# A change to a kernel

A Trainium2 kernel in raw Bass for eight cores. Each change is traced through the code before it is run; then its result is given, and at the end why.

## The inputs

From the reference program:

~~~python
kernel_name = 'mk_seq_preln_d1_jaxref_1024_0b9fb0'
def setup_inputs(seed: int = 0):
    np.random.seed(seed)
    _w = jnp.asarray
    def _L0_attn_setup():
        import jax, jax.numpy as jnp
        import numpy as np
        D_MODEL = 1024
        NUM_HEADS = 16
        HEAD_DIM = D_MODEL // NUM_HEADS
        BATCH = 4
        SEQ = 2048
        def circulant(x, c, b):
            d = c.shape[0]
            y = jnp.fft.irfft(jnp.fft.rfft(x, axis=-1) * jnp.fft.rfft(c), n=d, axis=-1)
            return y + b
        key = jax.random.key(seed)
        ks = jax.random.split(key, 9)
        scale = 1.0 / np.sqrt(D_MODEL)
        inp = {'x': jax.random.normal(ks[0], (BATCH, SEQ, D_MODEL), dtype=jnp.float32), 'wq_c': jax.random.normal(ks[1], (D_MODEL,), dtype=jnp.float32) * scale, 'wq_b': jnp.zeros((D_MODEL,), dtype=jnp.float32), 'wk_c': jax.random.normal(ks[2], (D_MODEL,), dtype=jnp.float32) * scale, 'wk_b': jnp.zeros((D_MODEL,), dtype=jnp.float32), 'wv_c': jax.random.normal(ks[3], (D_MODEL,), dtype=jnp.float32) * scale, 'wv_b': jnp.zeros((D_MODEL,), dtype=jnp.float32), 'wo_c': jax.random.normal(ks[4], (D_MODEL,), dtype=jnp.float32) * scale, 'wo_b': jnp.zeros((D_MODEL,), dtype=jnp.float32)}
        return inp
    _L0_attn_in = _L0_attn_setup()
    def _L0_ffn_setup():
        import jax, jax.numpy as jnp
        import numpy as np
        B, S, D = (1, 2048, 1024)
        E, K, F = (8, 2, 1408)
        NS = 2
        SCALE = 2.5
        def _swiglu_mlp(x, wg, wu, wd):
            return jax.nn.silu(x @ wg) * (x @ wu) @ wd
        key = jax.random.key(seed)
        ks = jax.random.split(key, 8)
        s = 0.02
        return {'hidden_states': jax.random.normal(ks[0], (B, S, D), jnp.float32), 'gate_w': jax.random.normal(ks[1], (E, D), jnp.float32) * s, 'w_gate': jax.random.normal(ks[2], (E, D, F), jnp.float32) * s, 'w_up': jax.random.normal(ks[3], (E, D, F), jnp.float32) * s, 'w_down': jax.random.normal(ks[4], (E, F, D), jnp.float32) * s, 'sw_gate': jax.random.normal(ks[5], (D, F * NS), jnp.float32) * s, 'sw_up': jax.random.normal(ks[6], (D, F * NS), jnp.float32) * s, 'sw_down': jax.random.normal(ks[7], (F * NS, D), jnp.float32) * s}
    _L0_ffn_in = _L0_ffn_setup()
    _d = {
        "L0_attn_x": _L0_attn_in["x"],
        "L0_attn_wq_c": _L0_attn_in["wq_c"],
        "L0_attn_wq_b": _L0_attn_in["wq_b"],
        "L0_attn_wk_c": _L0_attn_in["wk_c"],
        "L0_attn_wk_b": _L0_attn_in["wk_b"],
        "L0_attn_wv_c": _L0_attn_in["wv_c"],
        "L0_attn_wv_b": _L0_attn_in["wv_b"],
        "L0_attn_wo_c": _L0_attn_in["wo_c"],
        "L0_attn_wo_b": _L0_attn_in["wo_b"],
        "L0_ffn_gate_w": _L0_ffn_in["gate_w"],
        "L0_ffn_w_gate": _L0_ffn_in["w_gate"],
        "L0_ffn_w_up": _L0_ffn_in["w_up"],
        "L0_ffn_w_down": _L0_ffn_in["w_down"],
        "L0_ffn_sw_gate": _L0_ffn_in["sw_gate"],
        "L0_ffn_sw_up": _L0_ffn_in["sw_up"],
        "L0_ffn_sw_down": _L0_ffn_in["sw_down"],
    }
    _x0 = _d["L0_attn_x"]
    _d["L0_attn_x"] = jax.random.normal(jax.random.fold_in(jax.random.key(seed), 1), (4, 4096, 1024), dtype=_x0.dtype)
    del _x0
    return _d
~~~

## The kernel

This version passes the check below. Parts that the changes do not touch are left out, as marked.

~~~python
import numpy as np
from contextlib import ExitStack
import concourse.bass as bass
import concourse.mybir as mybir
from concourse.bass_utils import run_bass_kernel_spmd
F32 = mybir.dt.float32
BF16 = mybir.dt.bfloat16
I32 = mybir.dt.int32
AF = mybir.ActivationFunctionType
ALU = mybir.AluOpType
AX = mybir.AxisListType
SEQ, OWN, D = 4096, 2048, 1024
NDT = 8
NH, HD, NPAIR = 16, 64, 8
NTF, NTO = 32, 16
NCH = 4
NKC = 8
E, F, FS = 8, 1408, 2816
EPS = 1e-5
NFT, NFS = 11, 22
BLK = 256
NBLK = OWN * 2 // BLK + E - 1
NSLOT = NBLK * BLK
NPR = (NFT + 1) // 2
UA, UR = 0, 2 * NFS
UB = UR + NPR * NBLK
DA, DR = 0, 16
DB = DR + 4 * NBLK
SPC = 32
SPP = SPC * NCH
NSTEP = SPP * NPAIR
NPT = 6
NQK = NCH + NKC
NJOB = NQK + 8
NMM = NQK * NDT + 32 * NDT
V_COST = 0.32
JOB_STEPS = 120
def mms_through(u):
    cost = (NQK * NDT + 32 * NDT * V_COST) * min(1.0, (u + 1) / JOB_STEPS)
    if cost < NQK * NDT:
        return int(cost)
    return min(NMM, NQK * NDT + int((cost - NQK * NDT) / V_COST + 0.01))
def mm_job(m):
    if m < NQK * NDT:
        return m // NDT, m % NDT
    m -= NQK * NDT
    return NQK + m // (4 * NDT), m % (4 * NDT)
def jobs_through(u):
    m = mms_through(u)
    return m // NDT if m < NQK * NDT else NQK + (m - NQK * NDT) // (4 * NDT)
def oproj_job(T, dh):
    c = T // 4
    return (0, 12, 24, 32)[c] + 2 * (T % 4) + dh
def transpose_job(T):
    c = T // 4
    return (8, 20, 40, 44)[c] + T % 4
def oproj_through(at):
    return max(0, min(64, (64 * (at - 13) + 17) // 18))
def build_program():
    nc = bass.Bass("TRN2", target_bir_lowering=False)
    xf = nc.dram_tensor("xf", [SEQ, D], F32, kind="ExternalInput").ap()
    cq = nc.dram_tensor("cq", [D, D], F32, kind="ExternalInput").ap()
    ck = nc.dram_tensor("ck", [D, D], F32, kind="ExternalInput").ap()
    cv = nc.dram_tensor("cv", [D, D], F32, kind="ExternalInput").ap()
    co = nc.dram_tensor("co", [D, D], F32, kind="ExternalInput").ap()
    bT = nc.dram_tensor("bT", [128, 4 * NDT], F32, kind="ExternalInput").ap()
    bvR = nc.dram_tensor("bvR", [128, D], F32, kind="ExternalInput").ap()
    boR = nc.dram_tensor("boR", [128, D], F32, kind="ExternalInput").ap()
    gwT = nc.dram_tensor("gwT", [D, E], F32, kind="ExternalInput").ap()
    wg = nc.dram_tensor("wg", [E, D, F], F32, kind="ExternalInput").ap()
    wu = nc.dram_tensor("wu", [E, D, F], F32, kind="ExternalInput").ap()
    wd = nc.dram_tensor("wd", [E, F, D], F32, kind="ExternalInput").ap()
    swg = nc.dram_tensor("swg", [D, FS], F32, kind="ExternalInput").ap()
    swu = nc.dram_tensor("swu", [D, FS], F32, kind="ExternalInput").ap()
    swd = nc.dram_tensor("swd", [FS, D], F32, kind="ExternalInput").ap()
    out = nc.dram_tensor("out", [OWN, D], F32, kind="ExternalOutput").ap()
    x1s = nc.dram_tensor("x1s", [NTO, 128, D], F32, kind="Internal").ap()
    wgb = nc.dram_tensor("wgb", [E * 128, NDT * F], BF16, kind="Internal").ap()
    wub = nc.dram_tensor("wub", [E * 128, NDT * F], BF16, kind="Internal").ap()
    wdb = nc.dram_tensor("wdb", [E * 128, NFT * D], BF16, kind="Internal").ap()
    xsd = nc.dram_tensor("xsd", [NSLOT, D], BF16, kind="Internal").ap()
    ysd = nc.dram_tensor("ysd", [NSLOT, D], BF16, kind="Internal").ap()
    xr = xf.rearrange("(t p) d -> t p d", p=128)
    outr = out.rearrange("(t p) d -> t p d", p=128)
    with ExitStack() as ctx:
        En = ctx.enter_context
        def sem(name):
            return En(nc.semaphore(name))
        consts = En(nc.sbuf_tensor("consts", [128, 8], F32))
        C_EPS = consts[:, 0:1]
        C_NHALF = consts[:, 1:2]
        C_M12 = consts[:, 4:5]
        identB = En(nc.sbuf_tensor("identB", [128, 128], BF16))
        umat = En(nc.sbuf_tensor("umat", [128, 128], BF16))
        ones = En(nc.sbuf_tensor("ones", [128, 128], BF16))
        biasT = En(nc.sbuf_tensor("biasT", [128, 4 * NDT], F32))
        bv_sb = En(nc.sbuf_tensor("bv_sb", [128, D], F32))
        gw_sb = En(nc.sbuf_tensor("gw_sb", [128, NDT, E], BF16))
        m_ssq = En(nc.sbuf_tensor("m_ssq", [128, NTF], F32))
        m_rstd = En(nc.sbuf_tensor("m_rstd", [128, NTF], F32))
        bst = En(nc.sbuf_tensor("bst", [128, NTF, 12], F32))
        m_mv = En(nc.sbuf_tensor("m_mv", [128, NTF, 2], F32))
        m_negms = En(nc.sbuf_tensor("m_negms", [128, NTF], F32))
        gs_sb = En(nc.sbuf_tensor("gs_sb", [128, 2, 512], BF16))
        tab = En(nc.sbuf_tensor("tab", [128, 441], F32))
# ... lines 106 to 110 left out
        widx = En(nc.sbuf_tensor("widx", [128, NBLK], I32))
        sloti = En(nc.sbuf_tensor("sloti", [128, 2, NTO], I32))
        rt_w1 = En(nc.sbuf_tensor("rt_w1", [128, NTO], F32))
        rt_w2 = En(nc.sbuf_tensor("rt_w2", [128, NTO], F32))
        def at(name, shape, dtype, offset):
            return nc.alloc_sbuf_tensor_at(name, shape, dtype, offset=offset)
        OUT_AT, XN_AT, S2_AT, TOP_AT = 28640, 61408, 126944, 212960
        outT = at("outT", [128, NPAIR, OWN], BF16, OUT_AT)
        xnT = at("xnT", [128, NDT, SEQ], BF16, XN_AT)
        xst = at("xst", [128, 8, D], F32, OUT_AT)
        xnst = at("xnst", [128, 4, D], BF16, TOP_AT)
        zt = at("zt", [128, D], BF16, TOP_AT + 8192)
        tabi = at("tabi", [128, 441], I32, TOP_AT + 10240)
        with ExitStack() as c1:
            cc = c1.enter_context
            psT = [cc(nc.psum_tensor(f"psT{i}", [128, D], BF16)) for i in range(2)]
        with ExitStack() as c2:
# ... lines 128 to 134 left out
            PT = at("PT", [128, NPT, 1024], BF16, S2_AT + 61440)
            osb = at("osb", [128, 2, 1024], F32, S2_AT + 73728)
            invl = at("invl", [128, 2, 512], F32, S2_AT + 81920)
            psS = [cc(nc.psum_tensor(f"psS{i}", [128, 1024], F32)) for i in range(2)]
            psO = cc(nc.psum_tensor("psO", [128, 1024], F32))
            psP = [cc(nc.psum_tensor(f"psP{i}", [128, 512], F32)) for i in range(2)]
# ... lines 141 to 144 left out
        E_AT = XN_AT
# ... lines 146 to 150 left out
        SET_AT = [XN_AT + 32768, XN_AT + 32768 + 67584]
# ... lines 152 to 154 left out
        WS_AT = [S2_AT, SET_AT[1]]
# ... lines 156 to 158 left out
        WD_AT = [[SET_AT[0], S2_AT + 61440], [SET_AT[0], SET_AT[0] + 22528]]
# ... lines 160 to 163 left out
        C_AT = SET_AT[0] + 45056
# ... lines 165 to 167 left out
        R_AT = SET_AT[0] + 22528
# ... lines 169 to 185 left out
        with ExitStack() as c5:
            cc = c5.enter_context
            psGU = [cc(nc.psum_tensor(f"psGU{i}", [128, 512], F32)) for i in range(4)]
            psD = [cc(nc.psum_tensor(f"psD{i}", [128, 512], F32)) for i in range(2)]
            psX = [cc(nc.psum_tensor(f"psX{i}", [128, 512], F32)) for i in range(2)]
        psXb = [psX[i][:].bitcast(BF16) for i in range(2)]
        s_init = sem("init")
        s_const = sem("const")
        s_bias, s_gw, s_bv = sem("bias"), sem("gw"), sem("bv")
        s_xA = [sem(f"xA{i}") for i in range(8)]
        s_bn, s_mv, s_astat, s_neg = sem("bn"), sem("mv"), sem("astat"), sem("neg")
        s_xn, s_xnTp, s_xnTe = sem("xn"), sem("xnTp"), sem("xnTe")
        s_qk0, s_v0, s_qk0E, s_v0E = sem("qk0"), sem("v0"), sem("qk0E"), sem("v0E")
        s_wq = [sem(f"wq{i}") for i in range(2)]
        s_wk = [sem(f"wk{i}") for i in range(2)]
        s_wv = [sem(f"wv{i}") for i in range(2)]
        s_proj, s_projE = sem("proj"), sem("projE")
        s_qk, s_exp, s_pv, s_pvA = sem("qk"), sem("exp"), sem("pv"), sem("pvA")
        s_cpA, s_cpB, s_rec, s_norm = sem("cpA"), sem("cpB"), sem("rec"), sem("norm")
        s_wo, s_bo, s_stg, s_z, s_tab = sem("wo"), sem("bo"), sem("stg"), sem("z"), sem("tab")
        s_xo = [sem(f"xo{i}") for i in range(2)]
        s_xb, s_job, s_jobE = sem("xb"), sem("job"), sem("jobE")
        s_x1st = [sem(f"x1st{i}") for i in range(2)]
        s_bn2, s_mv2, s_rs2, s_neg2, s_xn2 = sem("bn2"), sem("mv2"), sem("rs2"), sem("neg2"), sem("xn2")
# ... lines 210 to 231 left out
        N_NORM = 2 * NCH * NPAIR
        def ws_level(h, q):
            return 16 * (q // 2 + 1 + h * (6 - q % 2))
        def sync_program(sp):
            for t in range(NTF):
# ... lines 237 to 243 left out
            def load_xo(c):
                sp.dma_start(out=xo[c % 2][:],
                             in_=xr[4 * c:4 * c + 4].rearrange("t p d -> p t d")).then_inc(s_xo[c % 2], 16)
            sp.wait_ge(s_proj, NJOB * (NPAIR - 1))
            sp.wait_ge(s_z, 16)
            load_xo(0)
# ... lines 250 to 261 left out
            def load_x1a(d):
                sp.dma_start(out=x1a[:, d % 4, :],
                             in_=x1s[d % 8, :, (d // 8) * 512:(d // 8 + 1) * 512]).then_inc(s_x1aL[d % 4], 16)
            def load_xs(j):
                sp.dma_start(out=xsN[j % 2][:],
                             in_=xsd[BLK * j:BLK * (j + 1), :].rearrange("(s p) d -> p s d", p=128)
                             ).then_inc(s_xs[j % 2], 16)
# ... lines 269 to 294 left out
            def load_ob(T):
                sp.dma_start(out=obuf[:, T % 3, :], in_=x1s[T]).then_inc(s_obL[T % 3], 16)
# ... lines 297 to 310 left out
            sp.wait_ge(s_obS[2], 32)
            sp.wait_ge(s_oB, 256)
        def gpsimd_program(gp):
            gp.memset(consts[:, 0:1], EPS)
            gp.memset(consts[:, 1:2], -0.5)
            gp.memset(consts[:, 2:3], 1.0 / D)
            gp.memset(consts[:, 4:5], -12.0)
            gp.memset(identB[:], 0.0).then_inc(s_init, 1)
            gp.wait_ge(s_init, 1)
            gp.affine_select(out=identB[:], in_=identB[:], compare_op=ALU.not_equal, fill=1.0,
                             base=0, pattern=[[-1, 128]], channel_multiplier=1).then_inc(s_init, 1)
            def load_pair(p):
                b, cols = p % 2, slice(128 * p, 128 * (p + 1))
                gp.dma_start(out=ckp[b][:], in_=ck.rearrange("(t p) n -> p t n", p=128)[:, :, cols]
                             ).then_inc(s_wk[b], 16)
                gp.dma_start(out=cvp[b][:], in_=cv.rearrange("(t p) n -> p t n", p=128)[:, :, cols]
                             ).then_inc(s_wv[b], 16)
                gp.dma_start(out=cqp[b][:], in_=cq.rearrange("(t p) n -> p t n", p=128)[:, :, cols]
                             ).then_inc(s_wq[b], 16)
            gp.dma_start(out=biasT[:], in_=bT).then_inc(s_bias, 16)
# ... lines 331 to 336 left out
            gp.memset(ones[:], 1.0)
            gp.memset(Vp[0][:, :, 64:128], 1.0).then_inc(s_const, 1)
            gp.memset(Vp[1][:, :, 64:128], 1.0).then_inc(s_const, 1)
            gp.dma_start(out=gw_sb[:], in_=gwT.rearrange("(t p) e -> p t e", p=128)).then_inc(s_gw, 16)
            gp.memset(zt[:], 0.0)
# ... lines 342 to 352 left out
            def stage(e):
                rows = slice(128 * e, 128 * (e + 1))
                gp.dma_start(out=wgb[rows, :].rearrange("p (t f) -> p t f", f=F),
                             in_=wg[e].rearrange("(t p) f -> p t f", p=128)).then_inc(s_stg, 16)
                gp.dma_start(out=wub[rows, :].rearrange("p (t f) -> p t f", f=F),
                             in_=wu[e].rearrange("(t p) f -> p t f", p=128)).then_inc(s_stg, 16)
                gp.dma_start(out=wdb[rows, :].rearrange("p (t d) -> p t d", d=D),
                             in_=wd[e].rearrange("(t p) d -> p t d", p=128)).then_inc(s_stg, 16)
            gp.wait_ge(s_xn, NTF - 4)
            load_pair(1)
            for p in range(2, NPAIR):
                if p == 2:
                    gp.wait_ge(s_qk0, NQK)
                    gp.wait_ge(s_v0, 8)
                else:
                    gp.wait_ge(s_proj, NJOB * (p - 2))
                load_pair(p)
                for e in ((0,), (1,), (2,), (3, 4), (5,), (6, 7))[p - 2]:
                    stage(e)
            def load_ws(h, q):
                cols = slice(256 * q, 256 * (q + 1))
                gp.dma_start(out=wgS[h][q % 2][:], in_=swg.rearrange("(t p) f -> p t f", p=128)[:, :, cols]
                             ).then_inc(s_wgS[q % 2], 16)
                gp.dma_start(out=wuS[h][q % 2][:], in_=swu.rearrange("(t p) f -> p t f", p=128)[:, :, cols]
                             ).then_inc(s_wuS[q % 2], 16)
            def load_wdS(h, dh):
                gp.dma_start(out=wdS[h][dh][:],
                             in_=swd.rearrange("(t p) d -> p t d", p=128)[:, :, dh * 512:(dh + 1) * 512]
                             ).then_inc(s_wdS[dh], 16)
            gp.wait_ge(s_proj, NJOB * (NPAIR - 1))
            gp.wait_ge(s_projE, NJOB * (NPAIR - 1))
            gp.dma_start(out=bv_sb[:], in_=boR).then_inc(s_bo, 16)
            gp.dma_start(out=co_sb[:], in_=co.rearrange("(t p) n -> p t n", p=128)).then_inc(s_wo, 16)
            gp.wait_ge(s_pv, SPP * (NPAIR - 1))
            load_ws(0, 0)
            load_ws(0, 1)
# ... lines 389 to 395 left out
            def scatter(i):
                T, k = i // 2, i % 2
                gp.indirect_dma_start(out=xsd[:, :],
                                      out_offset=bass.IndirectOffsetOnAxis(ap=sloti[:, k, T:T + 1], axis=0),
                                      in_=xn2n[:, T, :], in_offset=None).then_inc(s_sc, 16)
# ... lines 401 to 418 left out
            def gather_w(dst, src, j):
                return gp.indirect_dma_start(out=dst[:], out_offset=None, in_=src[:, :],
                                             in_offset=bass.IndirectOffsetOnAxis(ap=widx[:, j:j + 1], axis=0))
# ... lines 422 to 452 left out
            for q in range(2, NFT):
                gp.wait_ge(s_gu, 2 * (UB + 4 * (q - 1)))
                load_ws(1, q)
                for n in range(2 * (q - 2), min(NTO, 2 * (q - 1))):
                    T = (n + 8) % NTO
# ... lines 458 to 465 left out
        def tensor_program(pe):
            pe.wait_ge(s_init, 2)
            def project_first(n):
                pe.wait_ge(s_xnTe, 4 * (n + 1))
                if n == 0:
                    pe.wait_ge(s_wk[0], 16)
                    pe.wait_ge(s_wv[0], 16)
                    pe.wait_ge(s_wq[0], 16)
                i = n + min(n, NCH)
                for j, w in ((i, ckp[0]), (i + 1, cqp[0])):
                    if j == i + 1 and n >= NCH:
                        break
                    if j >= 2:
                        pe.wait_ge(s_qk0E, j - 1)
                    for dt in range(NDT):
                        mm = pe.matmul(psP[j % 2][:], w[:, dt, :], xnT[:, dt, n * 512:(n + 1) * 512],
                                       start=(dt == 0), stop=(dt == NDT - 1))
                    mm.then_inc(s_qk0, 1)
                if n >= 2:
                    pe.wait_ge(s_v0E, n - 1)
                for k in range(4):
                    for dt in range(NDT):
                        mm = pe.matmul(psO[:, (n % 2) * 512 + k * 128:(n % 2) * 512 + (k + 1) * 128],
                                       xnT[:, dt, (4 * n + k) * 128:(4 * n + k + 1) * 128],
                                       cvp[0][:, dt, :], start=(dt == 0), stop=(dt == NDT - 1))
                mm.then_inc(s_v0, 1)
            for t in range(NTF):
# ... lines 493 to 496 left out
                    mm = pe.transpose(psT[t % 2][:, dt * 128:(dt + 1) * 128],
                                      xnst[:, t % 4, dt * 128:(dt + 1) * 128], identB[:])
                mm.then_inc(s_xnTp, 1)
                if t >= 5 and t % 4 == 1:
                    project_first((t - 5) // 4)
            project_first(NKC - 1)
            def project(p, m):
                j, i = mm_job(m)
                b, pj = p % 2, psP[j % 2]
                q = NJOB * (p - 1) + j
                if m == 0:
                    pe.wait_ge(s_wq[b], 16 * (p // 2 + 1))
                    pe.wait_ge(s_wk[b], 16 * (p // 2 + 1))
                    pe.wait_ge(s_wv[b], 16 * (p // 2 + 1))
                if i == 0 and q >= 2:
                    pe.wait_ge(s_projE, q - 1)
                if j < NQK:
                    w, n = (cqp[b], j) if j < NCH else (ckp[b], j - NCH)
                    mm = pe.matmul(pj[:], w[:, i, :], xnT[:, i, n * 512:(n + 1) * 512],
                                   start=(i == 0), stop=(i == NDT - 1))
                else:
                    k, dt = i // NDT, i % NDT
                    kt = 4 * (j - NQK) + k
                    mm = pe.matmul(pj[:, k * 128:(k + 1) * 128], xnT[:, dt, kt * 128:(kt + 1) * 128],
                                   cvp[b][:, dt, :], start=(dt == 0), stop=(dt == NDT - 1))
                if i == (NDT if j < NQK else 4 * NDT) - 1:
                    mm.then_inc(s_proj, 1)
            def scores(g):
                p, u = g // SPP, g % SPP
                c, kt, b = u // SPC, u % SPC, p % 2
                if u == 0 and p == 0:
                    pe.wait_ge(s_qk0E, NQK)
                    pe.wait_ge(s_v0E, 8)
                elif u == 0:
                    pe.wait_ge(s_projE, NJOB * p)
                if g >= 2:
                    pe.wait_ge(s_exp, g - 1)
                for h in range(2):
                    rows = slice(64 * h, 64 * (h + 1))
                    mm = pe.matmul(psS[g % 2][:, h * 512:(h + 1) * 512],
                                   KTp[b][rows, kt * 128:(kt + 1) * 128],
                                   QTp[b][rows, c * 512:(c + 1) * 512],
                                   start=True, stop=True, tile_position=(64 * h, 0))
                mm.then_inc(s_qk, 1)
            def values(g):
                k, kt, b = g // SPC, g % SPC, (g // SPP) % 2
                pe.wait_ge(s_exp, g + 1)
                if kt == 0 and k:
                    pe.wait_ge(s_cpA, k)
                mm = pe.matmul(psO[:, 0:512], Vp[b][:, kt, 0:128], PT[:, g % NPT, 0:512],
                               start=(kt == 0), stop=(kt == SPC - 1))
                if kt == SPC - 1:
                    mm.then_inc(s_pvA, 1)
                if kt == 0 and k:
                    pe.wait_ge(s_cpB, k)
                pe.matmul(psO[:, 512:1024], Vp[b][:, kt, 64:192], PT[:, g % NPT, 512:1024],
                          start=(kt == 0), stop=(kt == SPC - 1)).then_inc(s_pv, 1)
            def oproj(c, m):
                T, dh, dt = 4 * c + m // 16, m // 8 % 2, m % 8
                n = oproj_job(T, dh)
                if m == 0:
                    pe.wait_ge(s_norm, 2 * (NCH * (NPAIR - 1) + c + 1))
                    pe.wait_ge(s_wo, 16)
                if dt == 0:
                    if n < 2:
                        pe.wait_ge(s_projE, NJOB * (NPAIR - 1))
                    else:
                        pe.wait_ge(s_jobE, n - 1)
                mm = pe.matmul(psX[n % 2][:], outT[:, dt, T * 128:(T + 1) * 128],
                               co_sb[:, dt, dh * 512:(dh + 1) * 512],
                               start=(dt == 0), stop=(dt == NDT - 1))
                if dt == NDT - 1:
                    mm.then_inc(s_job, 1)
            def turn(T):
                n = transpose_job(T)
                pe.wait_ge(s_xn2, T + 1)
                pe.wait_ge(s_jobE, n - 1)
                for dt in range(NDT):
                    mm = pe.transpose(psXb[n % 2][:, dt * 128:(dt + 1) * 128],
                                      xn2n[:, T, dt * 128:(dt + 1) * 128], identB[:])
                mm.then_inc(s_job, 1)
            scores(0)
            scores(1)
            for g in range(NSTEP):
                if g + 2 < NSTEP:
                    scores(g + 2)
                if g:
                    values(g - 1)
                p, u = g // SPP, g % SPP
                if p + 1 < NPAIR:
                    for m in range(mms_through(u - 1) if u else 0, mms_through(u)):
                        project(p + 1, m)
                else:
                    k, at = u // SPC, u % SPC
                    if k >= 2 and at in (8, 10, 12, 13):
                        turn(4 * (k - 2) + (8, 10, 12, 13).index(at))
                    if k >= 1:
                        for m in range(oproj_through(at - 1), oproj_through(at)):
                            oproj(k - 1, m)
            values(NSTEP - 1)
            def shared_unit(h, i):
                u, ft, ch = (UA, UB)[h] + i, i // 2, 2 * h + i % 2
                q, col = ft // 2, (ft % 2) * 128
                pg, pu = psGU[(2 * u) % 4], psGU[(2 * u + 1) % 4]
                if i % 4 == 0:
                    pe.wait_ge(s_wgS[q % 2], ws_level(h, q))
                    pe.wait_ge(s_wuS[q % 2], ws_level(h, q))
                if u >= 2:
                    pe.wait_ge(s_silu, u - 1)
                for dt in range(NDT):
                    mm = pe.matmul(pg[:], wgS[h][q % 2][:, dt, col:col + 128],
                                   xn2T[:, dt, ch * 512:(ch + 1) * 512],
                                   start=(dt == 0), stop=(dt == NDT - 1))
                mm.then_inc(s_gu, 1)
                if u >= 2:
                    pe.wait_ge(s_prod, u - 1)
                for dt in range(NDT):
                    mm = pe.matmul(pu[:], wuS[h][q % 2][:, dt, col:col + 128],
                                   xn2T[:, dt, ch * 512:(ch + 1) * 512],
                                   start=(dt == 0), stop=(dt == NDT - 1))
                mm.then_inc(s_gu, 1)
            def shared_down(h, d, T, dh):
                n = (DA, DB)[h] + d
                if d == 0:
                    pe.wait_ge(s_prod, (UA, UB)[h] + 2 * NFS)
                if h and d < 2:
                    pe.wait_ge(s_ydE, 4 * NBLK - 1 + d)
                elif h or d >= 2:
                    pe.wait_ge(s_dnE, 16 * h + d - 1)
                pe.wait_ge(s_wdS[dh], 16 * (h + 1))
# ... lines 627 to 630 left out
            def turn_slots(j):
                pe.wait_ge(s_xs[j % 2], 16 * (j // 2 + 1))
                for s in range(2):
                    if j:
                        pe.wait_ge(s_xsE, 2 * j - 1 + s)
                    for dt in range(NDT):
                        mm = pe.transpose(psXb[s][:, dt * 128:(dt + 1) * 128],
                                          xsN[j % 2][:, s, dt * 128:(dt + 1) * 128], identB[:])
                    mm.then_inc(s_xsP, 1)
# ... lines 640 to 660 left out
            def routed_down(j):
# ... lines 662 to 664 left out
                for s in range(2):
                    for dh in range(2):
# ... lines 667 to 675 left out
                        mm.then_inc(s_dn, 1)
            pe.wait_ge(s_exp, NSTEP)
            pe.wait_ge(s_jobE, 24)
            for i in range(2 * NFS):
# ... lines 680 to 706 left out
            for d in range(16):
                if d < 2:
                    pe.wait_ge(s_cpA, NCH * NPAIR)
                    pe.wait_ge(s_cpB, NCH * NPAIR)
                shared_down(0, d, d % 8, d // 8)
            for j in range(NBLK):
# ... lines 713 to 721 left out
        def scalar_program(act):
            act.wait_ge(s_init, 1)
            for t in range(NTF + 4):
                if t < NTF:
                    act.wait_ge(s_mv, t + 1)
                    act.activation(m_ssq[:, t:t + 1], m_mv[:, t, 1:2], AF.Ln, bias=C_EPS).then_inc(s_astat, 1)
                    act.wait_ge(s_astat, 2 * t + 1)
                    act.activation(m_rstd[:, t:t + 1], m_ssq[:, t:t + 1], AF.Exp,
                                   scale=-0.5).then_inc(s_astat, 1)
                if 1 <= t <= NTF:
                    n = t - 1
                    act.wait_ge(s_neg, n + 1)
                    if n >= 4:
                        act.wait_ge(s_xnTp, n - 3)
                    act.activation(xnst[:, n % 4, :], xst[:, n % 8, :], AF.Identity,
                                   bias=m_negms[:, n:n + 1], scale=m_rstd[:, n:n + 1]).then_inc(s_xn, 1)
                if t >= 9 and t % 4 == 1 or t == NTF + 3:
                    n = min((t - 9) // 4, NKC - 1) if t < NTF + 3 else NKC - 1
                    i = n + min(n, NCH)
                    if n == 0:
                        act.wait_ge(s_bias, 16)
                    act.wait_ge(s_qk0, i + 1)
                    act.activation(KTp[0][:, n * 512:(n + 1) * 512], psP[i % 2][:], AF.Identity,
                                   bias=biasT[:, NDT:NDT + 1]).then_inc(s_qk0E, 1)
                    if n < NCH:
                        act.wait_ge(s_qk0, i + 2)
                        act.activation(QTp[0][:, n * 512:(n + 1) * 512], psP[(i + 1) % 2][:], AF.Identity,
                                       bias=biasT[:, 0:1]).then_inc(s_qk0E, 1)
            def rstd2(c):
                act.wait_ge(s_mv2, 4 * c + 4)
                act.activation(m_ssq[:, 4 * c:4 * c + 4], m_mv[:, 4 * c:4 * c + 4, 1], AF.Ln,
                               bias=C_EPS).then_inc(s_rs2, 1)
                act.wait_ge(s_rs2, 2 * c + 1)
                act.activation(m_rstd[:, 4 * c:4 * c + 4], m_ssq[:, 4 * c:4 * c + 4], AF.Exp,
                               scale=-0.5).then_inc(s_rs2, 1)
            for g in range(NSTEP):
                act.wait_ge(s_qk, g + 1)
                if g >= NPT:
                    act.wait_ge(s_pv, g - NPT + 1)
                act.activation(PT[:, g % NPT, :], psS[g % 2][:], AF.Exp, bias=C_M12,
                               scale=0.125).then_inc(s_exp, 1)
                if g >= NSTEP - SPP:
                    k, at = g % SPP // SPC, g % SPC
                    if k >= 2 and at == 4:
                        rstd2(k - 2)
            rstd2(2)
            def silu(u, w):
                act.wait_ge(s_gu, 2 * u + 1)
                if u >= 2:
                    act.wait_ge(s_prod, u - 1)
                act.activation(gs_sb[:, u % 2, 0:w], psGU[(2 * u) % 4][:, 0:w], AF.Silu).then_inc(s_silu, 1)
            for i in range(2 * NFS):
                silu(UA + i, 512)
                if i == 5:
                    rstd2(3)
                if i == 13:
                    act.wait_ge(s_rt, 15)
                    act.activation(rt_d[:], rt_d[:], AF.Exp).then_inc(s_art, 1)
                    act.activation(rt_e2[:], rt_e2[:], AF.Exp).then_inc(s_art, 1)
            for j in range(NBLK):
                for i in range(NPR):
                    silu(UR + NPR * j + i, BLK * min(2, NFT - 2 * i))
                for s in range(2):
                    if j:
                        act.wait_ge(s_ys[s], 16 * j)
                    for dh in range(2):
                        n = DR + 4 * j + 2 * s + dh
                        act.wait_ge(s_dn, n + 1)
                        act.activation(yb[s][:, dh * 512:(dh + 1) * 512], psD[n % 2][:],
                                       AF.Copy).then_inc(s_ydE, 1)
            for i in range(2 * NFS):
                silu(UB + i, 512)
        def vector_program(dve):
            def stats(t):
                dve.wait_ge(s_xA[t % 8], 16 * (t // 8 + 1))
                dve.bn_stats(bst[:, t, 0:6], xst[:, t % 8, 0:512])
                dve.bn_stats(bst[:, t, 6:12], xst[:, t % 8, 512:1024]).then_inc(s_bn, 1)
            def v_out(b, p, kt, pv):
                v = Vp[b][:, kt:kt + 4, :].rearrange("p k (a b) -> p k a b", b=64)[:, :, 0:3:2, :]
                y, bb = bass.broadcast_tensor_aps(
                    pv.rearrange("p (k a b) -> p k a b", k=4, b=64),
                    bv_sb[:, p * 128:(p + 1) * 128].rearrange("p (k a b) -> p k a b", k=1, b=64))
                return dve.tensor_tensor(v, y, bb, ALU.add)
            for t in range(NTF + 4):
                if t < NTF:
# ... lines 807 to 815 left out
                if 3 <= t < NTF + 3:
                    n = t - 3
                    dve.wait_ge(s_xnTp, n + 1)
                    dve.tensor_copy(xnT[:, :, n * 128:(n + 1) * 128],
                                    psT[n % 2][:].rearrange("p (dt c) -> p dt c", c=128)).then_inc(s_xnTe, 1)
                if t >= 11 and t % 4 == 3:
                    n = (t - 11) // 4
                    if n == 0:
                        dve.wait_ge(s_bv, 16)
                    dve.wait_ge(s_v0, n + 1)
                    v_out(0, 0, 4 * n, psO[:, (n % 2) * 512:(n % 2 + 1) * 512]).then_inc(s_v0E, 1)
            dve.wait_ge(s_v0, NKC)
            v_out(0, 0, 4 * NKC - 4, psO[:, 512:1024]).then_inc(s_v0E, 1)
            def project_out(p, j):
                b, pj = p % 2, psP[j % 2]
                dve.wait_ge(s_proj, NJOB * (p - 1) + j + 1)
                if j < NCH:
                    if j == 0 and p >= 2:
                        dve.wait_ge(s_qk, SPP * (p - 1))
                    dve.tensor_scalar(QTp[b][:, j * 512:(j + 1) * 512], pj[:],
                                      biasT[:, p:p + 1], None, ALU.add).then_inc(s_projE, 1)
                elif j < NQK:
                    n = j - NCH
                    dve.tensor_scalar(KTp[b][:, n * 512:(n + 1) * 512], pj[:],
                                      biasT[:, NDT + p:NDT + p + 1], None, ALU.add).then_inc(s_projE, 1)
                else:
                    kt = 4 * (j - NQK)
                    if j == NQK and p >= 2:
                        dve.wait_ge(s_pv, SPP * (p - 1))
                    v_out(b, p, kt, pj[:]).then_inc(s_projE, 1)
            def copy_out(k):
                if k >= 2:
                    dve.wait_ge(s_norm, 2 * (k - 1))
                dve.wait_ge(s_pvA, k + 1)
                dve.tensor_copy(osb[:, k % 2, 0:512], psO[:, 0:512]).then_inc(s_cpA, 1)
                dve.wait_ge(s_pv, SPC * (k + 1))
                dve.tensor_copy(osb[:, k % 2, 512:1024], psO[:, 512:1024]).then_inc(s_cpB, 1)
            def invert(k, h):
                o, d = slice(64 * h, 64 * h + 64), slice(64 - 64 * h, 128 - 64 * h)
                if k >= 2:
                    dve.wait_ge(s_norm, 2 * (k - 1))
                dve.wait_ge(s_cpB if h else s_cpA, k + 1)
                dve.reciprocal(invl[o, k % 2, :], osb[d, k % 2, h * 512:(h + 1) * 512]).then_inc(s_rec, 1)
            def normalize(k, h):
                o, q = slice(64 * h, 64 * h + 64), slice((k % NCH) * 512, (k % NCH + 1) * 512)
                dve.wait_ge(s_rec, 2 * k + h + 1)
                dve.tensor_tensor(outT[o, k // NCH, q], osb[o, k % 2, h * 512:(h + 1) * 512],
                                  invl[o, k % 2, :], ALU.mult).then_inc(s_norm, 1)
            def oproj_out(T, dh):
                n, c = oproj_job(T, dh), T // 4
                xt = xo[c % 2][:, T % 4, dh * 512:(dh + 1) * 512]
                if dh == 0:
                    dve.wait_ge(s_xb, T + 1)
                dve.wait_ge(s_job, n + 1)
                dve.tensor_tensor(xt, xt, psX[n % 2][:], ALU.add).then_inc(s_jobE, 1)
                dve.wait_ge(s_jobE, n + 1)
                dve.bn_stats(bst[:, T, 6 * dh:6 * dh + 6], xt).then_inc(s_bn2, 1)
                if dh:
                    dve.wait_ge(s_bn2, 2 * T + 2)
                    dve.bn_aggr(m_mv[:, T, :], bst[:, T, :]).then_inc(s_mv2, 1)
            def norm2(T):
                c = T // 4
                if T % 4 == 0:
                    f = slice(4 * c, 4 * c + 4)
                    dve.wait_ge(s_rs2, 2 * c + 2)
                    dve.scalar_tensor_tensor(m_negms[:, f], m_mv[:, f, 0], -1.0, m_rstd[:, f],
                                             ALU.mult, ALU.mult).then_inc(s_neg2, 1)
                    dve.wait_ge(s_neg2, c + 1)
                dve.tensor_scalar(xn2n[:, T, :], xo[c % 2][:, T % 4, :], m_rstd[:, T:T + 1],
                                  m_negms[:, T:T + 1], ALU.mult, ALU.add).then_inc(s_xn2, 1)
            def turn_out(T):
                n = transpose_job(T)
                dve.wait_ge(s_job, n + 1)
                dve.tensor_copy(xn2T[:, :, T * 128:(T + 1) * 128],
                                psXb[n % 2].rearrange("p (dt c2) -> p dt c2", c2=128)).then_inc(s_jobE, 1)
            def shared_prod(h, i):
                u, ft, cols = (UA, UB)[h] + i, i // 2, slice((i % 2) * 512, (i % 2 + 1) * 512)
                dve.wait_ge(s_gu, 2 * u + 2)
                dve.wait_ge(s_silu, u + 1)
                dve.tensor_tensor(prodS[h][:, ft, cols], psGU[(2 * u + 1) % 4][:], gs_sb[:, u % 2, :],
                                  ALU.mult).then_inc(s_prod, 1)
            def routed_prod(j, i):
                u, w = UR + NPR * j + i, BLK * min(2, NFT - 2 * i)
                if i == 0 and j >= 2:
                    dve.wait_ge(s_dn, DR + 4 * (j - 1))
                dve.wait_ge(s_gu, 2 * u + 2)
                dve.wait_ge(s_silu, u + 1)
                p2 = prodR[j % 2][:].rearrange("p f s -> p (f s)")
                dve.tensor_tensor(p2[:, 512 * i:512 * i + w], psGU[(2 * u + 1) % 4][:, 0:w],
                                  gs_sb[:, u % 2, 0:w], ALU.mult).then_inc(s_prod, 1)
            def turn_slots_out(j):
                for s in range(2):
                    if j >= 2 and s == 0:
                        dve.wait_ge(s_gu, 2 * (UR + NPR * (j - 1)))
                    dve.wait_ge(s_xsP, 2 * j + s + 1)
                    dve.tensor_copy(xsT[j % 2][:, :, s * 128:(s + 1) * 128],
                                    psXb[s].rearrange("p (dt c2) -> p dt c2", c2=128)).then_inc(s_xsE, 1)
            def combine(n):
                T = (n + 8) % NTO
# ... lines 915 to 926 left out
            def per_tile(v):
                return v.rearrange("p (t o) -> p t o", o=1).broadcast_to([128, NTO, E])
# ... lines 929 to 962 left out
            def route_slots():
# ... lines 964 to 996 left out
                dve.wait_ge(s_rt, 29)
                dve.tensor_scalar(rt_eb[:], rt_eb[:], float(E - 1), 128.0, ALU.min, ALU.mult).then_inc(s_rt, 1)
                dve.wait_ge(s_rt, 30)
                dve.tensor_scalar(widx[:], rt_eb[:], t_pcol, None, ALU.add).then_inc(s_widx, 1)
# ... lines 1001 to 1007 left out
                dve.wait_ge(s_rt, 33)
                dve.reciprocal(rt_w1[:], rt_w1[:]).then_inc(s_rt, 1)
                dve.wait_ge(s_rt, 34)
                dve.tensor_scalar(rt_w1[:], rt_w1[:], 2.5, None, ALU.mult).then_inc(s_rt, 1)
# ... lines 1012 to 1015 left out
            dve.wait_ge(s_const, 3)
            for g in range(NSTEP + 16):
                p, u, k, at = g // SPP, g % SPP, g // SPC - 1, g % SPC
                if k >= 0 and at == 0:
                    copy_out(k)
                if p + 1 < NPAIR:
                    for j in range(jobs_through(u - 1) if u else 0, jobs_through(u)):
                        project_out(p + 1, j)
                if k >= 0 and at in (3, 8):
                    invert(k, 0 if at == 3 else 1)
                if k >= 0 and at in (5, 10):
                    normalize(k, 0 if at == 5 else 1)
                if NSTEP - SPP <= g < NSTEP:
                    c = u // SPC
                    if c >= 2 and at in (5, 6, 7, 9):
                        norm2(4 * (c - 2) + (5, 6, 7, 9).index(at))
                    if c >= 2 and at in (8, 10, 12, 13):
                        turn_out(4 * (c - 2) + (8, 10, 12, 13).index(at))
                    if c >= 1:
                        for m in range(oproj_through(at - 1) // 8, oproj_through(at) // 8):
                            oproj_out(4 * (c - 1) + m // 2, m % 2)
                if g >= NSTEP:
                    if at == 4:
                        shared_prod(0, 0)
# ... lines 1040 to 1091 left out
def _circulant(c):
    c = np.asarray(c, np.float32)
    idx = (np.arange(D)[None, :] - np.arange(D)[:, None]) % D
    return np.ascontiguousarray(c[idx])
def _biasT(b):
    return np.ascontiguousarray(np.asarray(b, np.float32).reshape(NDT, 128).T)
# ... lines 1098 to 1122 left out
    for core in range(8):
# ... lines 1124 to 1131 left out
def kernel(**inputs):
    nc = build_program()
    in_maps = make_inputs(inputs)
    res = run_bass_kernel_spmd(nc, in_maps, core_ids=list(range(8)))
    y = np.empty((4, SEQ, D), np.float32)
    for core in range(8):
        b, h = core // 2, core % 2
        y[b, h * OWN:(h + 1) * OWN] = res.results[core]["out"]
    return y
~~~

## The check

Each version is built for the chip and then run in the instruction-level simulator with its race detector on. The run must end, and the outputs must be finite and agree with the reference within bounds. A version can fail by a data race, a semaphore race, a deadlock, NaN or inf, wrong values, a read of memory that it has not written, or a refusal by the build. The simulator fills memory that was never written with NaN and refuses most reads of bytes that still belong to an earlier tile. The race detector takes semaphore waits and drains, with what follows from them, as order. Queue order serves between TensorE's matmuls and transposes, except in the row-tile case below; on another engine it does not order a compute instruction's write after an earlier compute instruction's read, whatever the distance. It also counts as data races, when nothing orders them, two engines on one PSUM bank and 32-partition quadrant, reads included; two matmuls from different row tiles of one tiling mode into one bank and quadrant; and two Pool instructions in which different Q7 cores both read or both write the same 16 partitions, the cores being counted from each operand's start partition. A wait on an engine's compute instruction covers its earlier compute instructions. Most reads of SBUF or PSUM bytes last written under another tensor's name are refused, padding included.

## Change 1, to the kernel above

~~~diff
--- before.py
+++ after.py
@@ -32,22 +32,19 @@
 NPT = 6
 NQK = NCH + NKC
 NJOB = NQK + 8
-NMM = NQK * NDT + 32 * NDT
-V_COST = 0.32
-JOB_STEPS = 120
-def mms_through(u):
-    cost = (NQK * NDT + 32 * NDT * V_COST) * min(1.0, (u + 1) / JOB_STEPS)
-    if cost < NQK * NDT:
-        return int(cost)
-    return min(NMM, NQK * NDT + int((cost - NQK * NDT) / V_COST + 0.01))
-def mm_job(m):
-    if m < NQK * NDT:
-        return m // NDT, m % NDT
-    m -= NQK * NDT
-    return NQK + m // (4 * NDT), m % (4 * NDT)
-def jobs_through(u):
-    m = mms_through(u)
-    return m // NDT if m < NQK * NDT else NQK + (m - NQK * NDT) // (4 * NDT)
+NGRP = NJOB // 2
+GRP_STEPS, GRP_WORK = 12, 11
+def group_slots(q):
+    return 2 * NDT if 2 * q < NQK else 8 * NDT
+def slots_at(u):
+    q, i = u // GRP_STEPS, u % GRP_STEPS
+    if q >= NGRP or i >= GRP_WORK:
+        return q, range(0)
+    n = group_slots(q)
+    return q, range(n * i // GRP_WORK, n * (i + 1) // GRP_WORK)
+def jobs_at(u):
+    q, i = u // GRP_STEPS, u % GRP_STEPS
+    return (2 * q, 2 * q + 1) if q < NGRP and i == GRP_WORK - 1 else ()
 def oproj_job(T, dh):
     c = T // 4
     return (0, 12, 24, 32)[c] + 2 * (T % 4) + dh
@@ -89,7 +86,6 @@
         consts = En(nc.sbuf_tensor("consts", [128, 8], F32))
         C_EPS = consts[:, 0:1]
         C_NHALF = consts[:, 1:2]
-        C_M12 = consts[:, 4:5]
         identB = En(nc.sbuf_tensor("identB", [128, 128], BF16))
         umat = En(nc.sbuf_tensor("umat", [128, 128], BF16))
         ones = En(nc.sbuf_tensor("ones", [128, 128], BF16))
@@ -200,7 +196,7 @@
         s_wk = [sem(f"wk{i}") for i in range(2)]
         s_wv = [sem(f"wv{i}") for i in range(2)]
         s_proj, s_projE = sem("proj"), sem("projE")
-        s_qk, s_exp, s_pv, s_pvA = sem("qk"), sem("exp"), sem("pv"), sem("pvA")
+        s_qk, s_exp, s_pv = sem("qk"), sem("exp"), sem("pv")
         s_cpA, s_cpB, s_rec, s_norm = sem("cpA"), sem("cpB"), sem("rec"), sem("norm")
         s_wo, s_bo, s_stg, s_z, s_tab = sem("wo"), sem("bo"), sem("stg"), sem("z"), sem("tab")
         s_xo = [sem(f"xo{i}") for i in range(2)]
@@ -314,7 +310,6 @@
             gp.memset(consts[:, 0:1], EPS)
             gp.memset(consts[:, 1:2], -0.5)
             gp.memset(consts[:, 2:3], 1.0 / D)
-            gp.memset(consts[:, 4:5], -12.0)
             gp.memset(identB[:], 0.0).then_inc(s_init, 1)
             gp.wait_ge(s_init, 1)
             gp.affine_select(out=identB[:], in_=identB[:], compare_op=ALU.not_equal, fill=1.0,
@@ -500,27 +495,31 @@
                 if t >= 5 and t % 4 == 1:
                     project_first((t - 5) // 4)
             project_first(NKC - 1)
-            def project(p, m):
-                j, i = mm_job(m)
-                b, pj = p % 2, psP[j % 2]
-                q = NJOB * (p - 1) + j
-                if m == 0:
+            def project(p, q, m):
+                n, b = group_slots(q), p % 2
+                ph, i = 2 * m // n, m % (n // 2)
+                if m == 0 and q == 0:
                     pe.wait_ge(s_wq[b], 16 * (p // 2 + 1))
                     pe.wait_ge(s_wk[b], 16 * (p // 2 + 1))
                     pe.wait_ge(s_wv[b], 16 * (p // 2 + 1))
-                if i == 0 and q >= 2:
-                    pe.wait_ge(s_projE, q - 1)
-                if j < NQK:
-                    w, n = (cqp[b], j) if j < NCH else (ckp[b], j - NCH)
-                    mm = pe.matmul(pj[:], w[:, i, :], xnT[:, i, n * 512:(n + 1) * 512],
-                                   start=(i == 0), stop=(i == NDT - 1))
-                else:
-                    k, dt = i // NDT, i % NDT
-                    kt = 4 * (j - NQK) + k
-                    mm = pe.matmul(pj[:, k * 128:(k + 1) * 128], xnT[:, dt, kt * 128:(kt + 1) * 128],
-                                   cvp[b][:, dt, :], start=(dt == 0), stop=(dt == NDT - 1))
-                if i == (NDT if j < NQK else 4 * NDT) - 1:
-                    mm.then_inc(s_proj, 1)
+                if m == 0 and (p > 1 or q):
+                    pe.wait_ge(s_projE, NJOB * (p - 1) + 2 * q)
+                for half in ((0, 1), (1, 0))[ph]:
+                    o, j = 64 * half, 2 * q + (half ^ ph)
+                    rows, pj = slice(o, o + 64), psP[half ^ ph]
+                    if j < NQK:
+                        w, t, dt = (cqp[b], j, i) if j < NCH else (ckp[b], j - NCH, i)
+                        mm = pe.matmul(pj[:], w[rows, dt, :], xnT[rows, dt, t * 512:(t + 1) * 512],
+                                       start=(ph == 0 and dt == 0), stop=(ph == 1 and dt == NDT - 1),
+                                       tile_position=(o, 0))
+                    else:
+                        k, dt = i // NDT, i % NDT
+                        kt = 4 * (j - NQK) + k
+                        mm = pe.matmul(pj[:, k * 128:(k + 1) * 128], xnT[rows, dt, kt * 128:(kt + 1) * 128],
+                                       cvp[b][rows, dt, :], start=(ph == 0 and dt == 0),
+                                       stop=(ph == 1 and dt == NDT - 1), tile_position=(o, 0))
+                    if m == n - 1:
+                        mm.then_inc(s_proj, 1)
             def scores(g):
                 p, u = g // SPP, g % SPP
                 c, kt, b = u // SPC, u % SPC, p % 2
@@ -538,19 +537,21 @@
                                    QTp[b][rows, c * 512:(c + 1) * 512],
                                    start=True, stop=True, tile_position=(64 * h, 0))
                 mm.then_inc(s_qk, 1)
-            def values(g):
+            def values(g, second):
                 k, kt, b = g // SPC, g % SPC, (g // SPP) % 2
-                pe.wait_ge(s_exp, g + 1)
-                if kt == 0 and k:
-                    pe.wait_ge(s_cpA, k)
-                mm = pe.matmul(psO[:, 0:512], Vp[b][:, kt, 0:128], PT[:, g % NPT, 0:512],
-                               start=(kt == 0), stop=(kt == SPC - 1))
-                if kt == SPC - 1:
-                    mm.then_inc(s_pvA, 1)
-                if kt == 0 and k:
-                    pe.wait_ge(s_cpB, k)
-                pe.matmul(psO[:, 512:1024], Vp[b][:, kt, 64:192], PT[:, g % NPT, 512:1024],
-                          start=(kt == 0), stop=(kt == SPC - 1)).then_inc(s_pv, 1)
+                if not second:
+                    pe.wait_ge(s_exp, g + 1)
+                    if kt == 0 and k:
+                        pe.wait_ge(s_cpA, k)
+                        pe.wait_ge(s_cpB, k)
+                for half in ((1, 0) if second else (0, 1)):
+                    head = (half + second + kt) % 2
+                    rows, o = slice(64 * half, 64 * half + 64), 512 * head
+                    mm = pe.matmul(psO[:, o:o + 512], Vp[b][rows, kt, 64 * head:64 * head + 128],
+                                   PT[rows, g % NPT, o:o + 512], start=(kt == 0 and not second),
+                                   stop=(kt == SPC - 1 and second), tile_position=(64 * half, 0))
+                if second:
+                    mm.then_inc(s_pv, 1)
             def oproj(c, m):
                 T, dh, dt = 4 * c + m // 16, m // 8 % 2, m % 8
                 n = oproj_job(T, dh)
@@ -578,14 +579,26 @@
             scores(0)
             scores(1)
             for g in range(NSTEP):
+                p, u = g // SPP, g % SPP
+                q, slots = slots_at(u)
+                first = g % SPC == 1
+                if g and not first:
+                    values(g - 1, False)
                 if g + 2 < NSTEP:
                     scores(g + 2)
+                if first:
+                    if p + 1 < NPAIR:
+                        for m in slots[:-1]:
+                            project(p + 1, q, m)
+                    values(g - 1, False)
+                    if p + 1 < NPAIR:
+                        for m in slots[-1:]:
+                            project(p + 1, q, m)
                 if g:
-                    values(g - 1)
-                p, u = g // SPP, g % SPP
+                    values(g - 1, True)
                 if p + 1 < NPAIR:
-                    for m in range(mms_through(u - 1) if u else 0, mms_through(u)):
-                        project(p + 1, m)
+                    for m in (() if first else slots):
+                        project(p + 1, q, m)
                 else:
                     k, at = u // SPC, u % SPC
                     if k >= 2 and at in (8, 10, 12, 13):
@@ -593,7 +606,8 @@
                     if k >= 1:
                         for m in range(oproj_through(at - 1), oproj_through(at)):
                             oproj(k - 1, m)
-            values(NSTEP - 1)
+            values(NSTEP - 1, False)
+            values(NSTEP - 1, True)
             def shared_unit(h, i):
                 u, ft, ch = (UA, UB)[h] + i, i // 2, 2 * h + i % 2
                 q, col = ft // 2, (ft % 2) * 128
@@ -758,7 +772,7 @@
                 act.wait_ge(s_qk, g + 1)
                 if g >= NPT:
                     act.wait_ge(s_pv, g - NPT + 1)
-                act.activation(PT[:, g % NPT, :], psS[g % 2][:], AF.Exp, bias=C_M12,
+                act.activation(PT[:, g % NPT, :], psS[g % 2][:], AF.Exp, bias=-12.0,
                                scale=0.125).then_inc(s_exp, 1)
                 if g >= NSTEP - SPP:
                     k, at = g % SPP // SPC, g % SPC
@@ -828,7 +842,7 @@
             v_out(0, 0, 4 * NKC - 4, psO[:, 512:1024]).then_inc(s_v0E, 1)
             def project_out(p, j):
                 b, pj = p % 2, psP[j % 2]
-                dve.wait_ge(s_proj, NJOB * (p - 1) + j + 1)
+                dve.wait_ge(s_proj, NJOB * (p - 1) + j // 2 * 2 + 2)
                 if j < NCH:
                     if j == 0 and p >= 2:
                         dve.wait_ge(s_qk, SPP * (p - 1))
@@ -846,19 +860,19 @@
             def copy_out(k):
                 if k >= 2:
                     dve.wait_ge(s_norm, 2 * (k - 1))
-                dve.wait_ge(s_pvA, k + 1)
+                dve.wait_ge(s_pv, SPC * (k + 1))
                 dve.tensor_copy(osb[:, k % 2, 0:512], psO[:, 0:512]).then_inc(s_cpA, 1)
-                dve.wait_ge(s_pv, SPC * (k + 1))
                 dve.tensor_copy(osb[:, k % 2, 512:1024], psO[:, 512:1024]).then_inc(s_cpB, 1)
-            def invert(k, h):
+            def invert(k, h, i):
                 o, d = slice(64 * h, 64 * h + 64), slice(64 - 64 * h, 128 - 64 * h)
                 if k >= 2:
                     dve.wait_ge(s_norm, 2 * (k - 1))
                 dve.wait_ge(s_cpB if h else s_cpA, k + 1)
-                dve.reciprocal(invl[o, k % 2, :], osb[d, k % 2, h * 512:(h + 1) * 512]).then_inc(s_rec, 1)
+                dve.reciprocal(invl[o, k % 2, 128 * i:128 * (i + 1)],
+                               osb[d, k % 2, h * 512 + 128 * i:h * 512 + 128 * (i + 1)]).then_inc(s_rec, 1)
             def normalize(k, h):
                 o, q = slice(64 * h, 64 * h + 64), slice((k % NCH) * 512, (k % NCH + 1) * 512)
-                dve.wait_ge(s_rec, 2 * k + h + 1)
+                dve.wait_ge(s_rec, 8 * k + 4 * h + 4)
                 dve.tensor_tensor(outT[o, k // NCH, q], osb[o, k % 2, h * 512:(h + 1) * 512],
                                   invl[o, k % 2, :], ALU.mult).then_inc(s_norm, 1)
             def oproj_out(T, dh):
@@ -1019,12 +1033,12 @@
                 if k >= 0 and at == 0:
                     copy_out(k)
                 if p + 1 < NPAIR:
-                    for j in range(jobs_through(u - 1) if u else 0, jobs_through(u)):
+                    for j in jobs_at(u):
                         project_out(p + 1, j)
-                if k >= 0 and at in (3, 8):
-                    invert(k, 0 if at == 3 else 1)
-                if k >= 0 and at in (5, 10):
-                    normalize(k, 0 if at == 5 else 1)
+                if k >= 0 and 2 <= at < 10:
+                    invert(k, (at - 2) // 4, (at - 2) % 4)
+                if k >= 0 and at in (7, 11):
+                    normalize(k, 0 if at == 7 else 1)
                 if NSTEP - SPP <= g < NSTEP:
                     c = u // SPC
                     if c >= 2 and at in (5, 6, 7, 9):
~~~

### Trace

1. Hunks, in order.
- Schedule helpers: `mms_through`, `mm_job`, `jobs_through` become `group_slots`, `slots_at`, `jobs_at`. Jobs go in pairs, 12 steps per group.
- `C_M12` and its memset go; the Exp takes `bias=-12.0`.
- `s_pvA` goes.
- `project(p, q, m)`: contraction split into two 64-row halves; `psP[0]` and `psP[1]` are filled together and the halves swap banks at phase 1.
- `values(g, second)`: the same split over `psO`'s two banks, in two calls.
- The PE main loop is reordered, with a `first` case at `g % SPC == 1`.
- `project_out` waits for the pair of jobs; `copy_out` waits only `s_pv`.
- `invert` goes in four pieces of 128; `normalize` has new `s_rec` levels and new steps.

2. Schedule by hand. NQK = 12, NJOB = 20, NGRP = 10. Groups q = 0..5 have 16 slots, q = 6..9 have 64. For n = 16, i = 0 gives range(0,1), i = 5 gives range(7,8), i = 6 gives range(8,10), i = 10 gives range(14,16); i = 11 is empty. For n = 64, i = 5 gives range(29,34) and i = 10 gives range(58,64). The last group ends at u = 118, inside SPP = 128. All slots are issued once. `jobs_at` fires at i = 10, in the step where PE issues the group's last slot, so 20 jobs per pair match `NJOB`.

3. Do the job semaphores agree? Both halves increment `s_proj` at m == n-1, so 2 per group. `project_out` for j = 0 and 1 waits 20(p-1)+2, for j = 18 and 19 waits 20(p-1)+20. PE's `s_projE` wait at m == 0 is 20(p-1)+2q, which means every earlier job of both banks has been read. For p = 1, q = 0 there is no wait, but `scores(0)` has waited `s_qk0E >= NQK`, which covers the first readers of `psP`. The `scores` wait of `NJOB * p` is met after all ten groups. These levels close.

4. Could the moved waits deadlock? At DVE step 32, `copy_out(0)` waits `s_pv >= 32`. The 32nd increment comes from `values(31, True)`, issued at PE step 32. PE needs `s_cpA` and `s_cpB` only at step 33, in `values(32, False)`, after `scores(35)` and most of the projection slots. `scores(35)` needs `s_exp >= 34`, and exp 33 needs `s_pv >= 28`, already given. No cycle here.

5. Does losing `s_pvA` leave `psO` unguarded? The first bank copy now waits `s_pv >= SPC * (k + 1)`, the last matmul of both banks. The rewrite of either bank waits both copies. The only printed user of `s_pvA` was `copy_out`. The readers are held off properly.

6. The inversion: pieces at 2..5 for h = 0 and 6..9 for h = 1, 8 increments per k. `normalize(k,0)` at 7 waits 8k+4, `normalize(k,1)` at 11 waits 8k+8; the pieces precede them on DVE. The rewrite of `invl` waits `s_norm >= 2(k-1)`, both normalizes of k-2. For the last k, g reaches NSTEP+15, so step 11 is run. This holds.

7. The bias: an ACTIVATE takes scale and bias as immediates or pointers, per the Trainium skill's ScalarE page, so -12.0 is a legal kind of operand. How this builder encodes the float is not printed. In printed code `consts[:, 4:5]` has no other reader.

8. Are the split sums complete? In `values`, kt = 0 first call: half 0, head 0, rows 0-63 with start; half 1, head 1, rows 64-127 with start. Second call: half 1, head (1+1+0)%2 = 0; half 0, head 1. Each head gets both halves once. At kt = 1 the first call gives half 0 head 1 and half 1 head 0. The Vp columns 0:128 and 64:192 are as before. At kt = 31 the second call stops both. In `project` phase 0 half 0 writes `psP[0]` and half 1 `psP[1]`; phase 1 swaps. Arithmetically right if the matmuls run in issue order.

9. Do they stay in order? `psO[:, 0:512]` is one 2 KiB bank. At kt = 0 it is written by tile (0,0) in `values(0, False)` and by tile (64,0) in `values(0, True)`, over all 128 output partitions. The Trainium skill's PSUM page says different row tiles may not access one bank at the same time and that software must synchronise them; a collision gives an error or silently wrong sums. The check likewise does not let queue order serve across row tiles.

10. Is there a semaphore between the two that covers the first? At a middle step, g = 10: `values(9, False)` waits `s_exp >= 10`; then `scores(12)` waits `s_exp >= 11`; then `values(9, True)` waits for nothing. Exp 10 depends on `s_qk >= 11`, that is, the completion of `scores(10)`, which was issued at step 8, before `values(9, False)`. Exp 10 also waits `s_pv >= 5`, which is `values(4)`. So no wait between the calls covers the tile (0,0) write of `values(9, False)`. The score matmuls between are row tiles themselves and write `psS`; tile (64,0) is ordered after its own earlier matmuls only.

11. The tightest places. At g = 1, `first` leaves one projection slot between the two calls. In the last pair there is no slot, so at g = 897 `values(896, False)` is followed directly by `values(896, True)`; the tail does the same with `values(NSTEP - 1, ...)`. The issue orders (0, 1) and (1, 0) put tile 64 twice running, so the first bank's second writer queues behind the other bank's first one. MATMULs do complete in program order by the TensorE page, which makes a real collision less likely, but that is no wait, and the check accepts none across row tiles.

12. `project` has the same hole. For q = 6, i = 5 the slots are 29..33: m = 31 writes `psP[0]` from tile (0,0) and `psP[1]` from (64,0), and m = 32 then writes `psP[0]` from (64,0). Nothing stands between. For q = 0, m = 7 and m = 8 lie in steps 5 and 6, with waits that cover scores of earlier steps, not slot 7 itself in general.

13. Before the change, `values` and `project` used the whole array; only `scores` was row-tiled, and its two tiles write different banks of `psS`. The hazard is new.

14. Weighing: counts, levels and sums close; the encoding of the float bias is an unprinted minor risk. Two row tiles writing one accumulator bank with no covering wait occur at every key step of every pair. The forecast is a data race, first on `psP` at a phase switch or `psO` in the opening steps.

Verdict before the run: it fails with a data race (chance of passing: 20 in 100).

### Result

The version failed with a data race.

~~~text
PsumBankConflict: PSUM bank conflict (core 0): PE WRITE(psO) and the earlier PE WRITE(psO) both use PSUM bank 4, partitions 0-31, and nothing orders them: the earlier instruction is PE instruction #619 and engine PE is only synchronized with PE instructions through #612. PSUM collision: two Tensor Engine matmuls from different row tiles (stationary operands at SBUF partitions 0 and 64, tiling mode 64x128) write the same PSUM bank quadrant (partitions 0-127 and 0-127) without ordering. The PE array runs different row tiles of one tiling mode concurrently; on trn2 this is NRT error 1004 (PSUM_COLLISION) at 4 or more fp32 columns per matmul and silently wrong sums at 1-2 columns.
Prior Instruction I-1220 :  PE Matmult out=[dt.float32@psO_set:[[1024, 128], [1, 512]]] in=[dt.bfloat16@PT_61_set:[[6144, 64], [1, 512]], dt.bfloat16@Vp0_59_set:[[6144, 64], [1, 128]]] start_tensor_calc=True stop_tensor_calc=False tile_size=(64, 128) tile_position=(0, 0) 
Current Instruction I-1224 :  PE Matmult out=[dt.float32@psO_set:[[1024, 128], [1, 512]]] in=[dt.bfloat16@PT_61_set+393216:[[6144, 64], [1, 512]], dt.bfloat16@Vp0_59_set+393216:[[6144, 64], [1, 128]]] start_tensor_calc=False stop_tensor_calc=False tile_size=(64, 128) tile_position=(64, 0) 
~~~

## Trying a fix

Steps 9 and 10 found this: `values(0, False)` writes `psO` bank 4 from tile 0 (#619), `values(0, True)` rewrites it from tile 64, and PE is synchronized only through #612. Here each tile switch within one bank that nothing else orders needs a wait on its predecessor or an explicit drain; step 12's `psP` switch needs one too.

~~~diff
--- before.py
+++ after.py
@@ -198,4 +198,5 @@
         s_proj, s_projE = sem("proj"), sem("projE")
         s_qk, s_exp, s_pv = sem("qk"), sem("exp"), sem("pv")
+        s_pvH, s_projH = sem("pvH"), sem("projH")
         s_cpA, s_cpB, s_rec, s_norm = sem("cpA"), sem("cpB"), sem("rec"), sem("norm")
         s_wo, s_bo, s_stg, s_z, s_tab = sem("wo"), sem("bo"), sem("stg"), sem("z"), sem("tab")
@@ -498,5 +499,8 @@
             def project(p, q, m):
                 n, b = group_slots(q), p % 2
-                ph, i = 2 * m // n, m % (n // 2)
+                ph, k, dt = m // NDT % 2, m // (2 * NDT), m % NDT
+                swap = (ph + k) % 2
+                per_pair = NGRP + 3 * (NGRP - NQK // 2)
+                turns = per_pair * (p - 1) + q + 3 * max(0, q - NQK // 2) + k + 1
                 if m == 0 and q == 0:
                     pe.wait_ge(s_wq[b], 16 * (p // 2 + 1))
@@ -505,14 +509,15 @@
                 if m == 0 and (p > 1 or q):
                     pe.wait_ge(s_projE, NJOB * (p - 1) + 2 * q)
-                for half in ((0, 1), (1, 0))[ph]:
-                    o, j = 64 * half, 2 * q + (half ^ ph)
-                    rows, pj = slice(o, o + 64), psP[half ^ ph]
+                if ph == 1 and dt == 0:
+                    pe.wait_ge(s_projH, turns)
+                for half in ((0, 1), (1, 0))[swap]:
+                    o, j = 64 * half, 2 * q + (half ^ swap)
+                    rows, pj = slice(o, o + 64), psP[half ^ swap]
                     if j < NQK:
-                        w, t, dt = (cqp[b], j, i) if j < NCH else (ckp[b], j - NCH, i)
+                        w, t = (cqp[b], j) if j < NCH else (ckp[b], j - NCH)
                         mm = pe.matmul(pj[:], w[rows, dt, :], xnT[rows, dt, t * 512:(t + 1) * 512],
                                        start=(ph == 0 and dt == 0), stop=(ph == 1 and dt == NDT - 1),
                                        tile_position=(o, 0))
                     else:
-                        k, dt = i // NDT, i % NDT
                         kt = 4 * (j - NQK) + k
                         mm = pe.matmul(pj[:, k * 128:(k + 1) * 128], xnT[rows, dt, kt * 128:(kt + 1) * 128],
@@ -521,4 +526,6 @@
                     if m == n - 1:
                         mm.then_inc(s_proj, 1)
+                if ph == 0 and dt == NDT - 1:
+                    mm.then_inc(s_projH, 1)
             def scores(g):
                 p, u = g // SPP, g % SPP
@@ -545,4 +552,6 @@
                         pe.wait_ge(s_cpA, k)
                         pe.wait_ge(s_cpB, k)
+                else:
+                    pe.wait_ge(s_pvH, g + 1)
                 for half in ((1, 0) if second else (0, 1)):
                     head = (half + second + kt) % 2
@@ -551,6 +560,5 @@
                                    PT[rows, g % NPT, o:o + 512], start=(kt == 0 and not second),
                                    stop=(kt == SPC - 1 and second), tile_position=(64 * half, 0))
-                if second:
-                    mm.then_inc(s_pv, 1)
+                mm.then_inc(s_pv if second else s_pvH, 1)
             def oproj(c, m):
                 T, dh, dt = 4 * c + m // 16, m // 8 % 2, m % 8
~~~

Self-waits cover every switch; other handovers keep the row tile or have a reader's wait. A hidden fault goes too: in value jobs, `start` for k = 1..3 cleared the bank's written bits before phase 1, so earlier halves would be overwritten. Each k now finishes both phases before the next start, with 22 switches per pair counted by `s_projH`. The unprinted tail around the later `normalize` steps remains the main risk; a pass is likely. Chance of passing: 82 in 100.

The patched version passed the check.

The pass confirms that the switches of row tile in `psO` and `psP` are now ordered; it was not run on a chip. It is a cure, and it gives up the overlap across each switch. The reordered V jobs, which switch four times a group instead of once, were not tested alone, so the start fault that the forecast names is not proven by a run. The forecast's main risk rested on left-out lines and did not show.

## Why change 1 failed

The deciding rule, in the message and on the Trainium skill's PSUM page alike, is that software must order writes from different row tiles of one tiling mode on one bank and quadrant. Full-array matmuls in queue order had met it.

For the V jobs a second rule of that page counts: a start clears the whole bank's written bits on the 32-partition quadrants that the matmul writes.

A chip has the first hazard, measured as error 1004 or silently wrong sums; whether these two writes overlap there is not run.

The trace in hindsight. Steps 9 and 10 decided it, with step 12 for `psP`, and their findings hold. Only the last clause of step 10, that tile (64,0) "is ordered after its own earlier matmuls only", is too narrow: the waits also order it after matmuls of both tiles up to `scores(10)`, but not after `values(9, False)`.

Step 8, "Arithmetically right if the matmuls run in issue order", is false for `project`'s V jobs. With `start=(ph == 0 and dt == 0)` phase 0 starts four times in one bank, so phase 1 overwrites blocks k = 0..2 at its first matmul instead of adding. Step 14's "sums close" falls with it. No run showed that fault by itself; the patched version finishes both phases of a block before the next start.

Step 4, "most of the projection slots", is false: u = 33 is q = 2, i = 9, slot 13 alone, and it is issued after `values(32, False)`.

Step 1's "waits only `s_pv`" passes over the `s_norm` wait of `copy_out`, which stays for k >= 2. Step 7's open point is settled: `bias=-12.0` stays in the patched version, which was built and passed.

To carry over. When a contraction is split over row tiles that add into one PSUM bank, look for a semaphore wait or a drain that covers the first tile's write before the second tile writes, and recheck every start flag in a bank that holds several column groups left open across the split.
